# Head and tail of the GNN kernel: first group's x load split by batch, last-group exponent/linear order on ScalarE, and the next-to-last group's output affine and finish rearranged between GpSimd and VectorE

A Trainium2 kernel in raw Bass, reviewed for correctness before it was run.

## The reference

~~~python
import numpy as np
import jax
import jax.numpy as jnp
def _softmax(x, axis=-1):
    return jax.nn.softmax(x, axis=axis)
def _gelu(x):
    return jax.nn.gelu(x, approximate=True)
def _silu(x):
    return jax.nn.silu(x)
def _sigmoid(x):
    return jax.nn.sigmoid(x)
def _layernorm(x, axis=-1, eps=1e-05):
    m = jnp.mean(x, axis=axis, keepdims=True)
    v = jnp.var(x, axis=axis, keepdims=True)
    return (x - m) / jnp.sqrt(v + eps)
def _scatter_add(tgt, idx, src, axis=0):
    return tgt.at[idx].add(src)
def _segment_sum(src, seg, n):
    return jax.ops.segment_sum(src, seg, n)
kernel_name = 'mk_adj_preln_d1_adj_r2_ed9cec'
def setup_inputs(seed: int=0):
    np.random.seed(seed)
    _w = jnp.asarray
    def _rec_inputs():
        import jax
        import jax.numpy as jnp
        _gk = jax.random.key(seed)
        x = -0.0004039 + 1 * jax.random.normal(jax.random.fold_in(_gk, 1), (64, 128, 384), jnp.float32)
        _a = jax.random.bernoulli(jax.random.fold_in(_gk, 2), 0.015625, (64, 128, 128))
        _a = jnp.logical_or(_a, jnp.swapaxes(_a, -1, -2))
        _a = jnp.logical_or(_a, jnp.eye(128, dtype=bool))
        _af = _a.astype(jnp.float32)
        adj = _af
        return (x, adj)
    x, adj = _rec_inputs()
    def _L0_gnn_setup():
        import jax, jax.numpy as jnp
        import numpy as np
        B, S, H, L = (32, 256, 384, 2)
        def _layer_norm(z, a, b, eps=0.001):
            mu = jnp.mean(z, axis=-1, keepdims=True)
            sigma = jnp.std(z, axis=-1, keepdims=True, ddof=1)
            return (z - mu) / (sigma + eps) * a + b
        key = jax.random.key(seed)
        ks = jax.random.split(key, 6)
        hidden_state = jax.random.normal(ks[0], (B, S, H), dtype=jnp.float32)
        adjacency_matrix = (jax.random.uniform(ks[1], (B, S, S)) < 0.2).astype(jnp.float32)
        W_left = 0.05 * jax.random.normal(ks[2], (L, H, H), dtype=jnp.float32)
        W_right = 0.05 * jax.random.normal(ks[3], (L, H, H), dtype=jnp.float32)
        W_lin = 0.05 * jax.random.normal(ks[4], (L, H, H), dtype=jnp.float32)
        b_lin = jnp.zeros((L, H), dtype=jnp.float32)
        ln_a = jnp.ones((L, H), dtype=jnp.float32)
        ln_b = jnp.zeros((L, H), dtype=jnp.float32)
        return {'hidden_state': hidden_state, 'adjacency_matrix': adjacency_matrix, 'W_left': W_left, 'W_right': W_right, 'W_lin': W_lin, 'b_lin': b_lin, 'ln_a': ln_a, 'ln_b': ln_b}
    _L0_gnn_all = _L0_gnn_setup()
    _L0_gnn_in = {k: v for k, v in _L0_gnn_all.items() if k in ('W_left', 'W_right', 'W_lin', 'b_lin', 'ln_a', 'ln_b')}
    del _L0_gnn_all
    return {'x': x, 'adj': adj, 'L0_gnn_W_left': _L0_gnn_in['W_left'], 'L0_gnn_W_right': _L0_gnn_in['W_right'], 'L0_gnn_W_lin': _L0_gnn_in['W_lin'], 'L0_gnn_b_lin': _L0_gnn_in['b_lin'], 'L0_gnn_ln_a': _L0_gnn_in['ln_a'], 'L0_gnn_ln_b': _L0_gnn_in['ln_b']}
def reference(x, adj, L0_gnn_W_left, L0_gnn_W_right, L0_gnn_W_lin, L0_gnn_b_lin, L0_gnn_ln_a, L0_gnn_ln_b):
    import jax
    import jax.numpy as jnp
    def _L0_gnn_ref(hidden_state, adjacency_matrix, W_left, W_right, W_lin, b_lin, ln_a, ln_b):
        import jax, jax.numpy as jnp
        import numpy as np
        B, S, H, L = (32, 256, 384, 2)
        def _layer_norm(z, a, b, eps=0.001):
            mu = jnp.mean(z, axis=-1, keepdims=True)
            sigma = jnp.std(z, axis=-1, keepdims=True, ddof=1)
            return (z - mu) / (sigma + eps) * a + b
        temper = float(np.sqrt(H))
        adj = adjacency_matrix
        adj_tri = jnp.triu(adj, k=1)
        diag_mask = jnp.triu(adj, k=0) - adj_tri
        h = hidden_state
        for l in range(L):
            m_left = jnp.einsum('bsh,oh->bso', h, W_left[l])
            m_right = jnp.einsum('bsh,oh->bso', h, W_right[l])
            u_left = jnp.einsum('bih,bjh->bij', h, m_left) / temper
            u_right = jnp.einsum('bih,bjh->bij', h, m_right) / temper
            u = u_left * adj_tri + u_left * diag_mask + u_right * jnp.swapaxes(adj_tri, 1, 2)
            delta_exp_u = jnp.exp(u) * adj
            attention = delta_exp_u / (jnp.sum(delta_exp_u, axis=2, keepdims=True) + 1e-10)
            h_lin = jnp.einsum('bsh,oh->bso', h, W_lin[l]) + b_lin[l]
            ctx = jnp.matmul(attention, h_lin)
            h = jax.nn.relu(_layer_norm(ctx, ln_a[l], ln_b[l]))
        return h
    h = jnp.maximum(_layernorm(x, axis=-1), 0.0)
    x = x + _L0_gnn_ref(h, adj, L0_gnn_W_left, L0_gnn_W_right, L0_gnn_W_lin, L0_gnn_b_lin, L0_gnn_ln_a, L0_gnn_ln_b)
    return x
_drawn_inputs = setup_inputs
def setup_inputs(seed=0):
    import zlib
    import numpy as np
    out = dict(_drawn_inputs(seed))
    spreads = {'L0_gnn_b_lin': (0.0, 0.1), 'L0_gnn_ln_a': (1.0, 0.2), 'L0_gnn_ln_b': (0.0, 0.1)}
    factors = {}
    for name, (base, spread) in spreads.items():
        noise = np.random.default_rng([zlib.crc32(name.encode()), seed]).standard_normal(out[name].shape)
        drawn = base * np.exp(spread * noise) if base else spread * noise
        out[name] = jnp.asarray(drawn.astype(out[name].dtype))
    for name, factor in factors.items():
        out[name] = (out[name] * factor).astype(out[name].dtype)
    return out
~~~

## The kernel before

This version passed the check below.

~~~python
import concourse.bass as bass
from concourse import mybir
from contextlib import ExitStack
def adj_gnn_kernel(nc, x, adj, adj_turned, W_left, W_right, W_lin_turned, b_lin, ln_a, ln_b, out):
    f32 = mybir.dt.float32
    f32r = mybir.dt.float32r
    ALU = mybir.AluOpType
    ACT = mybir.ActivationFunctionType
    BATCHES, S, H = x.shape
    LAYERS = W_left.shape[0]
    GROUP = 4
    GROUPS = BATCHES // GROUP
    PAIRS = GROUP // 2
    CH = H // 128
    COLS = GROUP * S
    HW = H + 2
    BLOCKS = 2 * CH
    HALF = BLOCKS // 2
    LAST = GROUPS - 1
    INV_TEMPER = 1.0 / float(H) ** 0.5
    DDOF = (H / (H - 1.0)) ** 0.5
    EPS_LN, EPS_IN, EPS_SUM = 1e-3, 1e-5, 1e-10
    PARTS = ((0, 0), (0, 1), (1, 0))
    def turn(layer, g):
        if layer == 0:
            return 0 if isinstance(g, int) and g == 0 else 2 * g - 1
        return 2 * GROUPS - 1 if isinstance(g, int) and g == LAST else 2 * g + 2
    x_g = x.rearrange("(g b) s h -> g s b h", b=GROUP)
    out_g = out.rearrange("(g b) s h -> g s b h", b=GROUP)
    adj_g = adj.rearrange("(g b) i j -> g i b j", b=GROUP)
    adjT_g = adj_turned.rearrange("(g b) j i -> g j b i", b=GROUP)
    ctx = ExitStack()
    with ctx:
        def sb(name, shape, dt=f32):
            return ctx.enter_context(nc.sbuf_tensor(name, shape, dt))
        def sem(name):
            return ctx.enter_context(nc.semaphore(name))
        w_raw = sb("w_raw", [128, 3, CH, H])
        w = [sb(f"w{p}", [128, LAYERS, 3, CH, H], f32r) for p in range(2)]
        LEFT, RIGHT, LIN = range(3)
        bias_row = sb("bias_row", [128, LAYERS, H])
        a_row = sb("a_row", [128, H])
        b_row = sb("b_row", [128, H])
        a_col = sb("a_col", [128, CH])
        b_col = sb("b_col", [128, CH])
        ident = sb("ident", [128, 128])
        tri = sb("tri", [128, 2, 128])
        half_pow = sb("half_pow", [128, GROUP])
        neg_half_pow = sb("neg_half_pow", [128, GROUP])
        CONSTS = 4
        x_in = sb("x_in", [128, GROUP, H])
        x_res = sb("x_res", [128, GROUP, H])
        adj_in = sb("adj_in", [128, GROUP, 128])
        adjT = sb("adjT", [128, 2, GROUP, 128])
        mask = sb("mask", [128, 2, GROUP, 2, 128])
        hT = [[sb(f"hT{l}{p}", [128, CH, COLS], f32r) for p in range(2)] for l in range(LAYERS)]
        nT = [sb(f"nT{p}", [128, CH, GROUP, 2, 128], f32r) for p in range(2)]
        h_lin = [sb(f"h_lin{p}", [128, GROUP, HW], f32r) for p in range(2)]
        expT = [sb(f"expT{p}", [128, GROUP, 128], f32r) for p in range(2)]
        lin_full = sb("lin_full", [128, GROUP, H])
        hT_full = sb("hT_full", [128, 2, COLS])
        u_masked = sb("u_masked", [128, PAIRS, 2, 2, 128])
        u_sum = sb("u_sum", [128, PAIRS, 2, 128])
        e_full = sb("e_full", [128, PAIRS, 2, 128])
        em_full = sb("em_full", [128, PAIRS, 2, 128])
        xn = sb("xn", [128, GROUP, H])
        z = [sb(f"z{l}", [128, GROUP, H]) for l in range(LAYERS)]
        x_bn = sb("x_bn", [128, GROUP, 6])
        x_mv = sb("x_mv", [128, GROUP, 2])
        x_var = sb("x_var", [128, GROUP])
        x_rstd = sb("x_rstd", [128, GROUP])
        c_bn = sb("c_bn", [128, GROUP, 6])
        c_mv = sb("c_mv", [128, GROUP, 2])
        c_eps = sb("c_eps", [128, GROUP])
        c_std = sb("c_std", [128, GROUP])
        c_den = sb("c_den", [128, GROUP])
        c_inv = sb("c_inv", [128, GROUP])
        c_shift = sb("c_shift", [128, GROUP])
        bank = [ctx.enter_context(nc.psum_tensor(f"bank{i}", [128, COLS], f32)) for i in range(8)]
        project_bank = bank[0:3]
        linear_bank = bank[3:5]
        score_bank = bank[5:7]
        context_bank = bank[3:7]
        raw_loaded = [sem(f"raw_loaded{i}") for i in range(3)]
        vec_loaded = sem("vec_loaded")
        weight_hi = sem("weight_hi")
        weight_lo = sem("weight_lo")
        const_base = sem("const_base")
        const_ready = sem("const_ready")
        x_loaded = sem("x_loaded")
        xres_loaded = sem("xres_loaded")
        adj_loaded = sem("adj_loaded")
        adjT_loaded = sem("adjT_loaded")
        out_stored = sem("out_stored")
        x_stats = sem("x_stats")
        x_moments = sem("x_moments")
        x_vareps = sem("x_vareps")
        x_scale = sem("x_scale")
        x_normed = sem("x_normed")
        mask_made = sem("mask_made")
        project_mm = sem("project_mm")
        project_hi = sem("project_hi")
        project_lo = sem("project_lo")
        linear_mm = sem("linear_mm")
        linear_full = sem("linear_full")
        linear_hi = sem("linear_hi")
        linear_lo = sem("linear_lo")
        score_mm = sem("score_mm")
        score_masked = sem("score_masked")
        score_sum = sem("score_sum")
        score_exp = sem("score_exp")
        exp_masked = sem("exp_masked")
        exp_hi = sem("exp_hi")
        exp_lo = sem("exp_lo")
        context_mm = sem("context_mm")
        ctx_stats = sem("ctx_stats")
        ctx_moments = sem("ctx_moments")
        ctx_std = sem("ctx_std")
        ctx_den = sem("ctx_den")
        ctx_inv = sem("ctx_inv")
        ctx_shift = sem("ctx_shift")
        ctx_normed = sem("ctx_normed")
        turn_mm = sem("turn_mm")
        turn_full = sem("turn_full")
        turn_hi = sem("turn_hi")
        turn_lo = sem("turn_lo")
        out_scaled = sem("out_scaled")
        out_shifted = sem("out_shifted")
        out_done = sem("out_done")
        last_scaled = sem("last_scaled")
        last_shifted = sem("last_shifted")
        block = ctx.enter_context(nc.Block())
        LAST_ORDER = (1, 2, 3, 0)
        VECS = 16 * 6
        def raw_source(n):
            l, m = divmod(n, 3)
            return (W_left, W_right, W_lin_turned)[m][l]
        def turn_bank(t, c):
            return bank[(7, 3, 4)[c]] if isinstance(t, int) and t < 2 else bank[7]
        def z_of(layer, g):
            return z[0] if isinstance(g, int) and g == LAST else z[layer]
        def hT_of(layer, g):
            return hT[0] if isinstance(g, int) and g == LAST else hT[layer]
        @block.sync
        def _(sp):
            def load_raw(n):
                sp.dma_start(w_raw[:, n % 3], raw_source(n).rearrange("(c p) h -> p c h", p=128)
                             ).then_inc(raw_loaded[n % 3], 16)
            def load_x(g):
                sp.dma_start(x_in[:, :, :], x_g[g]).then_inc(x_loaded, 16)
            def load_adj(g, slot):
                sp.dma_start(adjT[:, slot], adjT_g[g]).then_inc(adjT_loaded, 16)
                sp.dma_start(adj_in[:, :, :], adj_g[g]).then_inc(adj_loaded, 16)
            load_x(0)
            for n in range(3):
                load_raw(n)
            sp.wait_ge(x_normed, GROUP)
            load_x(1)
            load_adj(0, 0)
            for l in range(LAYERS):
                sp.dma_start(bias_row[:, l], b_lin[l:l + 1, :].to_broadcast([128, H])).then_inc(vec_loaded, 16)
            with nc.allow_non_contiguous_dma("a few hundred words, once"):
                sp.dma_start(a_col[:, :], ln_a[0].rearrange("(c p) -> p c", p=128)).then_inc(vec_loaded, 16)
                sp.dma_start(b_col[:, :], ln_b[0].rearrange("(c p) -> p c", p=128)).then_inc(vec_loaded, 16)
            sp.dma_start(a_row[:, :], ln_a[1:2, :].to_broadcast([128, H])).then_inc(vec_loaded, 16)
            sp.dma_start(b_row[:, :], ln_b[1:2, :].to_broadcast([128, H])).then_inc(vec_loaded, 16)
            for n in range(3, 6):
                sp.wait_ge(weight_lo, n - 2)
                load_raw(n)
            sp.wait_ge(x_normed, 2 * GROUP)
            load_x(2)
            def iteration(g, slot, has_prev, has_next):
                if has_prev:
                    if not (isinstance(g, int) and g == 1):
                        sp.wait_ge(out_stored, 16 * (g - 1))
                    sp.dma_start(x_res[:, :, :], x_g[g - 1]).then_inc(xres_loaded, 16)
                if has_prev and has_next and not (isinstance(g, int) and g + 2 > LAST):
                    sp.wait_ge(x_normed, GROUP * (g + 2))
                    load_x(g + 2)
                if has_next:
                    sp.wait_ge(mask_made, 2 * (g + 1))
                    if has_prev:
                        sp.wait_ge(exp_masked, PAIRS * (turn(1, g - 1) + 1))
                    load_adj(g + 1, 1 - slot)
                if has_prev:
                    sp.wait_ge(out_done, g)
                    sp.dma_start(out_g[g - 1], z[1][:, :, :]).then_inc(out_stored, 16)
            iteration(0, 0, False, True)
            iteration(1, 1, True, True)
            with sp.Fori(2, LAST - 2, 2) as g:
                iteration(g, 0, True, True)
                iteration(g + 1, 1, True, True)
            iteration(LAST - 1, 0, True, True)
            iteration(LAST, 1, True, False)
            for n, b in enumerate(LAST_ORDER):
                sp.wait_ge(out_done, LAST + n + 1)
                sp.dma_start(out_g[LAST][:, b], z[0][:, b, :]).then_inc(out_stored, 16)
            sp.wait_ge(out_stored, 16 * (LAST + GROUP))
        @block.tensor
        def _(pe):
            def project(layer, g, k):
                t = turn(layer, g)
                m, c = divmod(k, CH)
                if k == 0:
                    pe.wait_ge(turn_lo, CH * (t + 1))
                if isinstance(t, int) and t == 0:
                    if k >= 3:
                        pe.wait_ge(project_lo, k - 2)
                    pe.wait_ge(weight_lo, m + 1)
                else:
                    pe.wait_ge(project_lo, BLOCKS * t + k - 2)
                n = 0
                src = hT_of(layer, g)
                for o in range(CH):
                    for ws, hs in PARTS:
                        mm = pe.matmul(project_bank[k % 3][:, :], w[ws][:, layer, m, o, c * 128:(c + 1) * 128],
                                       src[hs][:, o, :], start=(n == 0), stop=(n == 3 * CH - 1))
                        n += 1
                mm.then_inc(project_mm, 1)
            def linear(layer, g, between=(None,) * GROUP):
                t = turn(layer, g)
                first = isinstance(t, int) and t == 0
                src = hT_of(layer, g)
                if first:
                    pe.wait_ge(weight_lo, LIN + 1)
                    pe.wait_ge(turn_full, CH)
                if isinstance(t, int) and t == 2:
                    pe.wait_ge(weight_lo, 6)
                for b in range(GROUP):
                    if b >= 2:
                        pe.wait_ge(linear_full, GROUP * t + b - 1)
                    elif not first:
                        pe.wait_ge(ctx_normed, GROUP * (t - 1) + b + 1)
                    n = 0
                    for c in range(CH):
                        for hs, ws in PARTS:
                            mm = pe.matmul(linear_bank[b % 2][:, 0:H], src[hs][:, c, b * S:(b + 1) * S],
                                           w[ws][:, layer, LIN, c, :], start=(n == 0), stop=(n == 3 * CH - 1))
                            n += 1
                    mm.then_inc(linear_mm, 1)
                    if between[b]:
                        between[b]()
            def scores(layer, g):
                t = turn(layer, g)
                pe.wait_ge(project_lo, BLOCKS * (t + 1))
                for p in range(PAIRS):
                    if not (isinstance(t, int) and t == 0):
                        pe.wait_ge(ctx_normed, GROUP * (t - 1) + 3 + p)
                    for b in (2 * p, 2 * p + 1):
                        n = 0
                        for c in range(CH):
                            for hs, ns in PARTS:
                                mm = pe.matmul(score_bank[p][:, (b % 2) * 2 * S:(b % 2 + 1) * 2 * S],
                                               hT_of(layer, g)[hs][:, c, b * S:(b + 1) * S],
                                               nT[ns][:, c, b, :, :].rearrange("p m i -> p (m i)"),
                                               start=(n == 0), stop=(n == 3 * CH - 1))
                                n += 1
                    mm.then_inc(score_mm, 1)
            def context(layer, g):
                t = turn(layer, g)
                for b in range(GROUP):
                    if b < 2:
                        pe.wait_ge(linear_full, GROUP * t + 3 + b)
                        if isinstance(t, int) and t == 0:
                            pe.wait_ge(turn_full, CH + 2 + b)
                    else:
                        pe.wait_ge(score_masked, PAIRS * t + b - 1)
                    if b % 2 == 0:
                        pe.wait_ge(exp_lo, PAIRS * t + b // 2 + 1)
                    pe.wait_ge(linear_lo, GROUP * t + b + 1)
                    for n, (es, ls) in enumerate(PARTS):
                        w = HW if ls == 0 else H
                        mm = pe.matmul(context_bank[b][:, 0:w], expT[es][:, b, :], h_lin[ls][:, b, 0:w],
                                       start=(n == 0), stop=(n == 2))
                    mm.then_inc(context_mm, 1)
            def turnover(t, c, src):
                if isinstance(t, int) and t < 2:
                    if t == 1:
                        pe.wait_ge(turn_full, c + 1)
                    if t == 1 and c > 0:
                        pe.wait_ge(linear_full, 2 + c)
                else:
                    pe.wait_ge(turn_full, CH * t + c)
                for b in range(GROUP):
                    mm = pe.transpose(turn_bank(t, c)[:, b * S:(b + 1) * S], src[:, b, c * 128:(c + 1) * 128], ident[:, :])
                mm.then_inc(turn_mm, 1)
            def turnover_x(g, c):
                if c == 0:
                    pe.wait_ge(x_normed, GROUP * (g + 1))
                turnover(turn(0, g), c, xn)
            def turnover_z(g, c):
                if c == 0:
                    pe.wait_ge(ctx_normed, GROUP * (turn(0, g) + 1))
                turnover(turn(1, g), c, z[0])
            def first_iteration():
                linear(0, 0)
                scores(0, 0)
                for c in range(CH):
                    turnover_x(1, c)
                for k in range(HALF):
                    project(0, 1, k)
                context(0, 0)
                for k in range(HALF, BLOCKS):
                    project(0, 1, k)
                for c in range(CH):
                    turnover_z(0, c)
            def iteration(g):
                linear(0, g)
                scores(0, g)
                for k in range(HALF):
                    project(1, g - 1, k)
                context(0, g)
                project(1, g - 1, HALF)
                turnover_x(g + 1, 0)
                project(1, g - 1, HALF + 1)
                project(1, g - 1, HALF + 2)
                linear(1, g - 1, (None, lambda: turnover_x(g + 1, 1), None, lambda: turnover_x(g + 1, 2)))
                scores(1, g - 1)
                for k in range(HALF):
                    project(0, g + 1, k)
                    turnover_z(g, k)
                context(1, g - 1)
                for k in range(HALF, BLOCKS):
                    project(0, g + 1, k)
            def last_iteration(g):
                linear(0, g)
                scores(0, g)
                for k in range(HALF):
                    project(1, g - 1, k)
                context(0, g)
                for k in range(HALF, BLOCKS):
                    project(1, g - 1, k)
                linear(1, g - 1, tuple((lambda c=c: turnover_z(g, c)) for c in range(CH)) + (None,))
                scores(1, g - 1)
                for k in range(HALF):
                    project(1, g, k)
                context(1, g - 1)
                for k in range(HALF, BLOCKS):
                    project(1, g, k)
                scores(1, g)
                linear(1, g)
                context(1, g)
            pe.wait_ge(const_ready, CONSTS)
            for c in range(CH):
                turnover_x(0, c)
            for k in range(BLOCKS):
                project(0, 0, k)
            first_iteration()
            with pe.Fori(1, LAST, 2) as g:
                iteration(g)
                iteration(g + 1)
            last_iteration(LAST)
        @block.scalar
        def _(act):
            def weight(n):
                l, m = divmod(n, 3)
                act.wait_ge(raw_loaded[n % 3], 16 * (n // 3 + 1))
                act.activation(w[0][:, l, m], w_raw[:, n % 3], ACT.Copy).then_inc(weight_hi, 1)
            def project(layer, g, k):
                t = turn(layer, g)
                m, c = divmod(k, CH)
                act.wait_ge(project_mm, BLOCKS * t + k + 1)
                act.activation(nT[0][:, c, :, m, :], project_bank[k % 3].rearrange("p (b i) -> p b i", b=GROUP),
                               ACT.Copy).then_inc(project_hi, 1)
            def linear(layer, g, between=(None,) * GROUP):
                t = turn(layer, g)
                for b in range(GROUP):
                    act.wait_ge(linear_full, GROUP * t + b + 1)
                    act.activation(h_lin[0][:, b, 0:H], lin_full[:, b, :], ACT.Copy).then_inc(linear_hi, 1)
                    if between[b]:
                        between[b]()
            def exponent(layer, g, p):
                t = turn(layer, g)
                act.wait_ge(score_sum, PAIRS * t + p + 1)
                act.activation(e_full[:, p], u_sum[:, p], ACT.Exp).then_inc(score_exp, 1)
            def exponent_hi(layer, g, p):
                t = turn(layer, g)
                act.wait_ge(exp_masked, PAIRS * t + p + 1)
                act.activation(expT[0][:, 2 * p:2 * p + 2, :], em_full[:, p], ACT.Copy).then_inc(exp_hi, 1)
            def normalise(layer, g, b):
                t = turn(layer, g)
                if b == 0:
                    act.wait_ge(ctx_shift, t + 1)
                    if layer == 1 and not (isinstance(g, int) and g in (0, LAST)):
                        act.wait_ge(out_stored, 16 * g)
                act.activation(z_of(layer, g)[:, b, :], context_bank[b][:, 0:H], ACT.Identity,
                               bias=c_shift[:, b:b + 1], scale=c_inv[:, b:b + 1]).then_inc(ctx_normed, 1)
            def turnover(t, c, affine):
                act.wait_ge(turn_mm, CH * t + c + 1)
                slot = c % 2
                if c == 2 or not (isinstance(t, int) and t == 0):
                    act.wait_ge(turn_lo, CH * t + (0, -1, 1)[c])
                if affine:
                    act.activation(hT_full[:, slot], turn_bank(t, c)[:, :], ACT.Relu, bias=b_col[:, c:c + 1],
                                   scale=a_col[:, c:c + 1]).then_inc(turn_full, 1)
                else:
                    act.activation(hT_full[:, slot], turn_bank(t, c)[:, :], ACT.Relu).then_inc(turn_full, 1)
            def turnover_x(g, c):
                turnover(turn(0, g), c, False)
            def turnover_z(g, c):
                turnover(turn(1, g), c, True)
            def first_iteration():
                linear(0, 0)
                exponent(0, 0, 0)
                for c in range(CH):
                    turnover_x(1, c)
                exponent(0, 0, 1)
                for p in range(PAIRS):
                    exponent_hi(0, 0, p)
                for k in range(HALF + 1):
                    project(0, 1, k)
                for b in range(GROUP):
                    normalise(0, 0, b)
                project(0, 1, HALF + 1)
                project(0, 1, HALF + 2)
                for c in range(CH):
                    turnover_z(0, c)
            def iteration(g):
                linear(0, g)
                for p in range(PAIRS):
                    exponent(0, g, p)
                project(1, g - 1, 0)
                for p in range(PAIRS):
                    exponent_hi(0, g, p)
                for k in range(1, HALF + 1):
                    project(1, g - 1, k)
                turnover_x(g + 1, 0)
                project(1, g - 1, HALF + 1)
                for b in range(GROUP):
                    normalise(0, g, b)
                project(1, g - 1, HALF + 2)
                linear(1, g - 1, (None, lambda: turnover_x(g + 1, 1), None, lambda: turnover_x(g + 1, 2)))
                for p in range(PAIRS):
                    exponent(1, g - 1, p)
                project(0, g + 1, 0)
                turnover_z(g, 0)
                for p in range(PAIRS):
                    exponent_hi(1, g - 1, p)
                for k in range(1, HALF):
                    project(0, g + 1, k)
                    turnover_z(g, k)
                project(0, g + 1, HALF)
                project(0, g + 1, HALF + 1)
                for b in range(GROUP):
                    normalise(1, g - 1, b)
                project(0, g + 1, HALF + 2)
            def last_iteration(g):
                linear(0, g)
                for p in range(PAIRS):
                    exponent(0, g, p)
                project(1, g - 1, 0)
                for p in range(PAIRS):
                    exponent_hi(0, g, p)
                for k in range(1, HALF + 2):
                    project(1, g - 1, k)
                for b in range(GROUP):
                    normalise(0, g, b)
                project(1, g - 1, HALF + 2)
                linear(1, g - 1, tuple((lambda c=c: turnover_z(g, c)) for c in range(CH)) + (None,))
                for p in range(PAIRS):
                    exponent(1, g - 1, p)
                project(1, g, 0)
                for p in range(PAIRS):
                    exponent_hi(1, g - 1, p)
                for k in range(1, HALF + 2):
                    project(1, g, k)
                normalise(1, g - 1, 0)
                normalise(1, g - 1, 1)
                project(1, g, HALF + 2)
                normalise(1, g - 1, 2)
                normalise(1, g - 1, 3)
                for p in range(PAIRS):
                    exponent(1, g, p)
                for p in range(PAIRS):
                    exponent_hi(1, g, p)
                linear(1, g)
                normalise(1, g, 0)
            weight(0)
            for c in range(CH):
                turnover_x(0, c)
            weight(1)
            project(0, 0, 0)
            for k in range(1, 5):
                weight(k + 1)
                project(0, 0, k)
            project(0, 0, 5)
            act.wait_ge(vec_loaded, VECS)
            first_iteration()
            iteration(1)
            with act.Fori(2, LAST - 1, 2) as g:
                iteration(g)
                iteration(g + 1)
            iteration(LAST - 1)
            last_iteration(LAST)
        @block.vector
        def _(dve):
            def weight(n):
                l, m = divmod(n, 3)
                dve.wait_ge(weight_hi, n + 1)
                dve.tensor_tensor(w[1][:, l, m], w_raw[:, n % 3], w[0][:, l, m].bitcast(f32),
                                  ALU.subtract).then_inc(weight_lo, 1)
            def project(layer, g, k):
                t = turn(layer, g)
                m, c = divmod(k, CH)
                dve.wait_ge(project_hi, BLOCKS * t + k + 1)
                dve.tensor_tensor(nT[1][:, c, :, m, :], project_bank[k % 3].rearrange("p (b i) -> p b i", b=GROUP),
                                  nT[0][:, c, :, m, :].bitcast(f32), ALU.subtract).then_inc(project_lo, 1)
            def linear(layer, g, between=(None,) * GROUP):
                t = turn(layer, g)
                def full(b):
                    dve.wait_ge(linear_mm, GROUP * t + b + 1)
                    dve.tensor_tensor(lin_full[:, b, :], linear_bank[b % 2][:, 0:H], bias_row[:, layer, :],
                                      ALU.add).then_inc(linear_full, 1)
                def low(b):
                    dve.wait_ge(linear_hi, GROUP * t + b + 1)
                    dve.tensor_tensor(h_lin[1][:, b, 0:H], lin_full[:, b, :], h_lin[0][:, b, 0:H].bitcast(f32),
                                      ALU.subtract).then_inc(linear_lo, 1)
                for b in range(GROUP):
                    full(b)
                    if b:
                        low(b - 1)
                    if between[b]:
                        between[b]()
                low(GROUP - 1)
            def scores(layer, g, slot, x_next=None, between=None):
                t = turn(layer, g)
                if x_next is not None:
                    dve.wait_ge(x_stats, GROUP * (x_next + 1))
                for p in range(PAIRS):
                    dve.wait_ge(score_mm, PAIRS * t + p + 1)
                    if p == 0:
                        dve.wait_ge(mask_made, 2 * (g + 1))
                    dve.tensor_tensor(u_masked[:, p].rearrange("p b m i -> p (b m i)"), score_bank[p][:, :],
                                      mask[:, slot, 2 * p:2 * p + 2].rearrange("p b m i -> p (b m i)"),
                                      ALU.mult).then_inc(score_masked, 1)
                    dve.wait_ge(score_masked, PAIRS * t + p + 1)
                    dve.tensor_tensor(u_sum[:, p], u_masked[:, p, :, 0, :], u_masked[:, p, :, 1, :],
                                      ALU.add).then_inc(score_sum, 1)
                    if p == 0 and x_next is not None:
                        x_moments_of(x_next)
                    if p == 0 and between:
                        between()
            def context_stats(layer, g):
                t = turn(layer, g)
                for b in range(GROUP):
                    dve.wait_ge(context_mm, GROUP * t + b + 1)
                    dve.bn_stats(c_bn[:, b, :], context_bank[b][:, 0:H]).then_inc(ctx_stats, 1)
                dve.wait_ge(ctx_stats, GROUP * (t + 1))
                for b in range(GROUP):
                    dve.tensor_scalar(c_eps[:, b:b + 1], context_bank[b][:, H:H + 1], EPS_SUM, EPS_LN,
                                      ALU.add, ALU.mult).then_inc(ctx_moments, 1)
                for b in range(GROUP):
                    dve.bn_aggr(c_mv[:, b, :], c_bn[:, b, :]).then_inc(ctx_moments, 1)
            def context_scale(layer, g):
                t = turn(layer, g)
                dve.wait_ge(ctx_std, t + 1)
                dve.scalar_tensor_tensor(out=c_den[:, :], in0=c_std[:, :], scalar=DDOF, in1=c_eps[:, :],
                                         op0=ALU.mult, op1=ALU.add).then_inc(ctx_den, 1)
                dve.wait_ge(ctx_den, t + 1)
                dve.reciprocal(c_inv[:, :], c_den[:, :]).then_inc(ctx_inv, 1)
                dve.wait_ge(ctx_inv, t + 1)
                dve.scalar_tensor_tensor(out=c_shift[:, :], in0=c_mv[:, :, 0], scalar=-1.0, in1=c_inv[:, :],
                                         op0=ALU.mult, op1=ALU.mult).then_inc(ctx_shift, 1)
            def x_statistics(g, b):
                if b == 0:
                    dve.wait_ge(x_loaded, 16 * (g + 1))
                dve.bn_stats(x_bn[:, b, :], x_in[:, b, :]).then_inc(x_stats, 1)
            def x_moments_of(g):
                for b in range(GROUP):
                    dve.bn_aggr(x_mv[:, b, :], x_bn[:, b, :]).then_inc(x_moments, 1)
                dve.wait_ge(x_moments, GROUP * (g + 1))
                dve.tensor_scalar(x_var[:, :], x_mv[:, :, 1], EPS_IN, None, ALU.add).then_inc(x_vareps, 1)
            def x_normalise(g):
                dve.wait_ge(x_scale, g + 1)
                if isinstance(g, int) and g == 1:
                    dve.wait_ge(turn_mm, CH)
                for b in range(GROUP):
                    dve.tensor_scalar(xn[:, b, :], x_in[:, b, :], x_mv[:, b, 0:1], x_rstd[:, b:b + 1],
                                      ALU.subtract, ALU.mult).then_inc(x_normed, 1)
            def turnover(dst, t, c):
                slot = c % 2
                dve.wait_ge(turn_full, CH * t + c + 1)
                dve.tensor_copy(dst[0][:, c, :], hT_full[:, slot]).then_inc(turn_hi, 1)
                dve.wait_ge(turn_hi, CH * t + c + 1)
                dve.tensor_tensor(dst[1][:, c, :], hT_full[:, slot], dst[0][:, c, :].bitcast(f32),
                                  ALU.subtract).then_inc(turn_lo, 1)
            def turnover_x(g, c):
                turnover(hT[0], turn(0, g), c)
            def turnover_z(g, c):
                turnover(hT_of(1, g), turn(1, g), c)
            def finish(g):
                dve.wait_ge(xres_loaded, 16 * (g + 1))
                dve.wait_ge(out_shifted, g + 1)
                dve.scalar_tensor_tensor(out=z[1][:, :, :], in0=z[1][:, :, :], scalar=0.0, in1=x_res[:, :, :],
                                         op0=ALU.max, op1=ALU.add).then_inc(out_done, 1)
            def x_statistics_of(g):
                return tuple((lambda b=b: x_statistics(g, b)) for b in range(GROUP))
            def first_iteration():
                linear(0, 0)
                scores(0, 0, 0, between=lambda: turnover_x(1, 0))
                for c in range(1, CH):
                    turnover_x(1, c)
                for k in range(HALF):
                    project(0, 1, k)
                context_stats(0, 0)
                project(0, 1, HALF)
                context_scale(0, 0)
                project(0, 1, HALF + 1)
                project(0, 1, HALF + 2)
                for c in range(CH):
                    turnover_z(0, c)
            def iteration(g, slot, has_finish=True):
                linear(0, g, x_statistics_of(g + 1))
                scores(0, g, slot, g + 1)
                project(1, g - 1, 0)
                project(1, g - 1, 1)
                x_normalise(g + 1)
                project(1, g - 1, 2)
                context_stats(0, g)
                project(1, g - 1, HALF)
                context_scale(0, g)
                turnover_x(g + 1, 0)
                project(1, g - 1, HALF + 1)
                project(1, g - 1, HALF + 2)
                linear(1, g - 1, (None, None, lambda: turnover_x(g + 1, 1), None))
                turnover_x(g + 1, 2)
                if has_finish:
                    finish(g - 2)
                scores(1, g - 1, 1 - slot)
                for k in range(HALF):
                    project(0, g + 1, k)
                    turnover_z(g, k)
                context_stats(1, g - 1)
                project(0, g + 1, HALF)
                context_scale(1, g - 1)
                project(0, g + 1, HALF + 1)
                project(0, g + 1, HALF + 2)
            def last_iteration(g, slot):
                linear(0, g)
                scores(0, g, slot)
                for k in range(HALF):
                    project(1, g - 1, k)
                context_stats(0, g)
                project(1, g - 1, HALF)
                context_scale(0, g)
                project(1, g - 1, HALF + 1)
                project(1, g - 1, HALF + 2)
                linear(1, g - 1, (None,) + tuple((lambda c=c: turnover_z(g, c)) for c in range(CH)))
                finish(g - 2)
                scores(1, g - 1, 1 - slot)
                for k in range(HALF):
                    project(1, g, k)
                context_stats(1, g - 1)
                project(1, g, HALF)
                context_scale(1, g - 1)
                project(1, g, HALF + 1)
                project(1, g, HALF + 2)
                scores(1, g, slot)
                linear(1, g)
                context_stats(1, g)
                own = LAST_ORDER[:-1]
                dve.wait_ge(ctx_moments, 2 * GROUP * (turn(1, g) + 1))
                for b in own:
                    dve.scalar_tensor_tensor(out=z[0][:, b, :], in0=context_bank[b][:, 0:H], scalar=c_mv[:, b, 0:1],
                                             in1=a_row[:, :], op0=ALU.subtract, op1=ALU.mult).then_inc(last_scaled, 1)
                context_scale(1, g)
                dve.wait_ge(last_scaled, len(own))
                for b in own:
                    dve.scalar_tensor_tensor(out=z[0][:, b, :], in0=z[0][:, b, :], scalar=c_inv[:, b:b + 1],
                                             in1=b_row[:, :], op0=ALU.mult, op1=ALU.add).then_inc(last_shifted, 1)
                finish(g - 1)
                for n, b in enumerate(LAST_ORDER):
                    if n < len(own):
                        dve.wait_ge(last_shifted, n + 1)
                    else:
                        dve.wait_ge(out_shifted, g + 1)
                    dve.scalar_tensor_tensor(out=z[0][:, b, :], in0=z[0][:, b, :], scalar=0.0, in1=x_in[:, b, :],
                                             op0=ALU.max, op1=ALU.add).then_inc(out_done, 1)
            for b in range(GROUP):
                x_statistics(0, b)
            dve.wait_ge(x_stats, GROUP)
            x_moments_of(0)
            x_normalise(0)
            weight(0)
            for c in range(CH):
                turnover_x(0, c)
            weight(1)
            for b in range(GROUP):
                x_statistics(1, b)
            dve.wait_ge(x_stats, 2 * GROUP)
            x_moments_of(1)
            project(0, 0, 0)
            for k in range(1, 5):
                weight(k + 1)
                project(0, 0, k)
            x_normalise(1)
            project(0, 0, 5)
            dve.wait_ge(vec_loaded, VECS)
            first_iteration()
            iteration(1, 1, False)
            with dve.Fori(2, LAST - 1, 2) as g:
                iteration(g, 0)
                iteration(g + 1, 1)
            iteration(LAST - 1, 0)
            last_iteration(LAST, 1)
        @block.gpsimd
        def _(pool):
            def setup():
                pool.memset(ident[:, :], 0.0).then_inc(const_base, 1)
                pool.memset(tri[:, :, :], INV_TEMPER).then_inc(const_base, 1)
                pool.memset(h_lin[0][:, :, H:HW].bitcast(f32), 0.0).then_inc(const_base, 1)
                pool.memset(half_pow[:, :], 0.5).then_inc(const_base, 1)
                pool.memset(neg_half_pow[:, :], -0.5).then_inc(const_base, 1)
                pool.wait_ge(const_base, 5)
                pool.affine_select(out=ident[:, :], in_=ident[:, :], compare_op=ALU.not_equal, fill=1.0,
                                   base=0, pattern=[[-1, 128]], channel_multiplier=1).then_inc(const_ready, 1)
                pool.memset(h_lin[0][:, :, H:H + 1].bitcast(f32), 1.0).then_inc(const_ready, 1)
                pool.affine_select(out=tri[:, 0, :], in_=tri[:, 0, :], compare_op=ALU.is_ge, fill=0.0,
                                   base=0, pattern=[[-1, 128]], channel_multiplier=1).then_inc(const_ready, 1)
                pool.affine_select(out=tri[:, 1, :], in_=tri[:, 1, :], compare_op=ALU.is_ge, fill=0.0,
                                   base=-1, pattern=[[1, 128]], channel_multiplier=-1).then_inc(const_ready, 1)
            def x_power(g):
                pool.wait_ge(x_vareps, g + 1)
                pool.tensor_tensor(x_rstd[:, :], x_var[:, :], neg_half_pow[:, :], ALU.pow).then_inc(x_scale, 1)
            def exponent(layer, g, slot):
                t = turn(layer, g)
                for p in range(PAIRS):
                    pool.wait_ge(score_exp, PAIRS * t + p + 1)
                    pool.tensor_tensor(em_full[:, p], e_full[:, p], adjT[:, slot, 2 * p:2 * p + 2, :],
                                       ALU.mult).then_inc(exp_masked, 1)
                for p in range(PAIRS):
                    pool.wait_ge(exp_hi, PAIRS * t + p + 1)
                    pool.tensor_tensor(expT[1][:, 2 * p:2 * p + 2, :], em_full[:, p],
                                       expT[0][:, 2 * p:2 * p + 2, :].bitcast(f32), ALU.subtract).then_inc(exp_lo, 1)
            def context_std(layer, g):
                t = turn(layer, g)
                pool.wait_ge(ctx_moments, 2 * GROUP * (t + 1))
                pool.tensor_tensor(c_std[:, :], c_mv[:, :, 1], half_pow[:, :], ALU.pow).then_inc(ctx_std, 1)
            def masks(g, slot):
                pool.wait_ge(adjT_loaded, 16 * (g + 1))
                pool.wait_ge(adj_loaded, 16 * (g + 1))
                tri_of = [tri[:, m:m + 1, :].to_broadcast([128, GROUP, 128]) for m in range(2)]
                pool.tensor_tensor(mask[:, slot, :, 0, :], adjT[:, slot], tri_of[0], ALU.mult).then_inc(mask_made, 1)
                pool.tensor_tensor(mask[:, slot, :, 1, :], adj_in[:, :, :], tri_of[1], ALU.mult).then_inc(mask_made, 1)
            def finish(g):
                t = turn(1, g)
                pool.wait_ge(ctx_normed, GROUP * (t + 1))
                rows = [r[:, :].unsqueeze(1).to_broadcast([128, GROUP, H]) for r in (a_row, b_row)]
                pool.tensor_tensor(z[1][:, :, :], z[1][:, :, :], rows[0], ALU.mult).then_inc(out_scaled, 1)
                pool.wait_ge(out_scaled, g + 1)
                pool.tensor_tensor(z[1][:, :, :], z[1][:, :, :], rows[1], ALU.add).then_inc(out_shifted, 1)
            def finish_last(g):
                b = LAST_ORDER[-1]
                pool.wait_ge(ctx_normed, GROUP * turn(1, g) + 1)
                pool.tensor_tensor(z[0][:, b, :], z[0][:, b, :], a_row[:, :], ALU.mult).then_inc(out_scaled, 1)
                pool.wait_ge(out_scaled, g + 1)
                pool.tensor_tensor(z[0][:, b, :], z[0][:, b, :], b_row[:, :], ALU.add).then_inc(out_shifted, 1)
            def iteration(g, slot, has_prev, has_next):
                exponent(0, g, slot)
                if has_next and has_prev:
                    x_power(g + 1)
                context_std(0, g)
                if has_prev:
                    exponent(1, g - 1, 1 - slot)
                    context_std(1, g - 1)
                if has_next:
                    masks(g + 1, 1 - slot)
                if has_prev:
                    finish(g - 1)
            setup()
            x_power(0)
            x_power(1)
            pool.wait_ge(const_ready, CONSTS)
            masks(0, 0)
            pool.wait_ge(vec_loaded, VECS)
            iteration(0, 0, False, True)
            with pool.Fori(1, LAST, 2) as g:
                iteration(g, 1, True, True)
                iteration(g + 1, 0, True, True)
            iteration(LAST, 1, True, False)
            exponent(1, LAST, 1)
            context_std(1, LAST)
            finish_last(LAST)
_INS = ["x", "adj", "adj_turned", "L0_gnn_W_left", "L0_gnn_W_right", "L0_gnn_W_lin_turned", "L0_gnn_b_lin", "L0_gnn_ln_a", "L0_gnn_ln_b"]
_OUT = ((64, 128, 384), "float32")
def kernel(**inputs):
    import numpy as _np
    import concourse.bacc as _bacc
    from concourse import mybir as _mybir
    from concourse.bass_utils import run_bass_kernel_spmd as _run
    nc = _bacc.Bacc("TRN2", target_bir_lowering=False, num_devices=1)
    arrays, args = {}, []
    for name in _INS:
        a = inputs[name.removesuffix("_turned")]
        a = _np.ascontiguousarray(_np.swapaxes(a, 1, 2) if name.endswith("_turned") else a)
        arrays[f"in_{name}_dram"] = a
        args.append(nc.dram_tensor(f"in_{name}_dram", a.shape, _mybir.dt.from_np(a.dtype), kind="ExternalInput").ap())
    args.append(nc.dram_tensor("out_0_dram", _OUT[0], _mybir.dt.from_np(_np.dtype(_OUT[1])), kind="ExternalOutput").ap())
    adj_gnn_kernel(nc, *args)
    r = _run(nc, [arrays], core_ids=[0])
    return r.results[0]["out_0_dram"]
~~~

## The change

The change shortens the kernel's start and end. Group 0 of `x` arrives as four per-batch DMAs with a semaphore each, so statistics can begin on the first batch before the rest land. At the tail, ScalarE interleaves `exponent_hi` with `linear`. VectorE takes over the scale and shift of group `LAST - 1` from GpSimd, and that group's finish moves into the last `linear`, so GpSimd is free for the last exponent work.

~~~diff
--- before.py
+++ after.py
@@ -87,8 +87,9 @@
         weight_lo = sem("weight_lo")
         const_base = sem("const_base")
         const_ready = sem("const_ready")
         x_loaded = sem("x_loaded")
+        x0_loaded = [sem(f"x0_loaded{b}") for b in range(GROUP)]
         xres_loaded = sem("xres_loaded")
         adj_loaded = sem("adj_loaded")
         adjT_loaded = sem("adjT_loaded")
         out_stored = sem("out_stored")
@@ -150,9 +151,10 @@
                 sp.dma_start(x_in[:, :, :], x_g[g]).then_inc(x_loaded, 16)
             def load_adj(g, slot):
                 sp.dma_start(adjT[:, slot], adjT_g[g]).then_inc(adjT_loaded, 16)
                 sp.dma_start(adj_in[:, :, :], adj_g[g]).then_inc(adj_loaded, 16)
-            load_x(0)
+            for b in range(GROUP):
+                sp.dma_start(x_in[:, b, :], x_g[0][:, b]).then_inc(x0_loaded[b], 16)
             for n in range(3):
                 load_raw(n)
             sp.wait_ge(x_normed, GROUP)
             load_x(1)
@@ -470,11 +472,9 @@
                 normalise(1, g - 1, 2)
                 normalise(1, g - 1, 3)
                 for p in range(PAIRS):
                     exponent(1, g, p)
-                for p in range(PAIRS):
-                    exponent_hi(1, g, p)
-                linear(1, g)
+                linear(1, g, (lambda: exponent_hi(1, g, 0), lambda: exponent_hi(1, g, 1), None, None))
                 normalise(1, g, 0)
             weight(0)
             for c in range(CH):
                 turnover_x(0, c)
@@ -504,9 +504,9 @@
                 m, c = divmod(k, CH)
                 dve.wait_ge(project_hi, BLOCKS * t + k + 1)
                 dve.tensor_tensor(nT[1][:, c, :, m, :], project_bank[k % 3].rearrange("p (b i) -> p b i", b=GROUP),
                                   nT[0][:, c, :, m, :].bitcast(f32), ALU.subtract).then_inc(project_lo, 1)
-            def linear(layer, g, between=(None,) * GROUP):
+            def linear(layer, g, between=(None,) * GROUP, early=None):
                 t = turn(layer, g)
                 def full(b):
                     dve.wait_ge(linear_mm, GROUP * t + b + 1)
                     dve.tensor_tensor(lin_full[:, b, :], linear_bank[b % 2][:, 0:H], bias_row[:, layer, :],
@@ -516,8 +516,10 @@
                     dve.tensor_tensor(h_lin[1][:, b, 0:H], lin_full[:, b, :], h_lin[0][:, b, 0:H].bitcast(f32),
                                       ALU.subtract).then_inc(linear_lo, 1)
                 for b in range(GROUP):
                     full(b)
+                    if early and b == 1:
+                        early()
                     if b:
                         low(b - 1)
                     if between[b]:
                         between[b]()
@@ -561,10 +563,12 @@
                 dve.wait_ge(ctx_inv, t + 1)
                 dve.scalar_tensor_tensor(out=c_shift[:, :], in0=c_mv[:, :, 0], scalar=-1.0, in1=c_inv[:, :],
                                          op0=ALU.mult, op1=ALU.mult).then_inc(ctx_shift, 1)
             def x_statistics(g, b):
-                if b == 0:
-                    dve.wait_ge(x_loaded, 16 * (g + 1))
+                if isinstance(g, int) and g == 0:
+                    dve.wait_ge(x0_loaded[b], 16)
+                elif b == 0:
+                    dve.wait_ge(x_loaded, 16 * g)
                 dve.bn_stats(x_bn[:, b, :], x_in[:, b, :]).then_inc(x_stats, 1)
             def x_moments_of(g):
                 for b in range(GROUP):
                     dve.bn_aggr(x_mv[:, b, :], x_bn[:, b, :]).then_inc(x_moments, 1)
@@ -654,10 +658,15 @@
                 project(1, g, HALF)
                 context_scale(1, g - 1)
                 project(1, g, HALF + 1)
                 project(1, g, HALF + 2)
+                rows = [r[:, :].unsqueeze(1).to_broadcast([128, GROUP, H]) for r in (a_row, b_row)]
+                dve.wait_ge(ctx_normed, GROUP * (turn(1, g - 1) + 1))
+                dve.tensor_tensor(z[1][:, :, :], z[1][:, :, :], rows[0], ALU.mult).then_inc(out_scaled, 1)
+                dve.wait_ge(out_scaled, g)
+                dve.tensor_tensor(z[1][:, :, :], z[1][:, :, :], rows[1], ALU.add).then_inc(out_shifted, 1)
                 scores(1, g, slot)
-                linear(1, g)
+                linear(1, g, early=lambda: finish(g - 1))
                 context_stats(1, g)
                 own = LAST_ORDER[:-1]
                 dve.wait_ge(ctx_moments, 2 * GROUP * (turn(1, g) + 1))
                 for b in own:
@@ -667,9 +676,8 @@
                 dve.wait_ge(last_scaled, len(own))
                 for b in own:
                     dve.scalar_tensor_tensor(out=z[0][:, b, :], in0=z[0][:, b, :], scalar=c_inv[:, b:b + 1],
                                              in1=b_row[:, :], op0=ALU.mult, op1=ALU.add).then_inc(last_shifted, 1)
-                finish(g - 1)
                 for n, b in enumerate(LAST_ORDER):
                     if n < len(own):
                         dve.wait_ge(last_shifted, n + 1)
                     else:
@@ -764,9 +772,9 @@
                     exponent(1, g - 1, 1 - slot)
                     context_std(1, g - 1)
                 if has_next:
                     masks(g + 1, 1 - slot)
-                if has_prev:
+                if has_prev and has_next:
                     finish(g - 1)
             setup()
             x_power(0)
             x_power(1)
~~~

## The check

The check is the build for the chip, then a run in the instruction-level simulator with its race detector on. The run must end, and the outputs must be finite and agree with the reference within bounds. The ways it can end:

A. it passes
B. a data race: two accesses to the same memory (SBUF, PSUM or DRAM) that nothing orders, a PSUM bank conflict among them
C. a semaphore race: a wait that different increments can meet, or an increment or clear that is not ordered with a wait and can change what the wait sees
D. deadlock or hang: instructions wait on each other for ever, whether the build finds the cycle, the simulator stops, or the run times out
E. NaN or inf turns up in an output or on the way
F. wrong values: finite, but they differ from the reference by more than the check allows
G. a read of memory that was never written or still holds another tile's data, or an access out of bounds
H. the build refuses the kernel: no space, an operand or instruction that the hardware rules do not allow, or a check of the builder such as low-precision accumulation
I. the chip stops the program with an error

## The review, before the run

Constants: GROUPS = 16, LAST = 15, turn(0,15) = 29, turn(1,14) = 30, turn(1,15) = 31.

**Least trusted place: `out_scaled` and `out_shifted` now have two incrementing engines.**
- GpSimd `finish` now runs only under `has_prev and has_next`, so for groups 0..13. That gives 14 increments of each semaphore.
- VectorE adds number 15 and `finish_last` adds number 16.
- Number 15 cannot satisfy GpSimd's `out_scaled >= 14` early. VectorE first passes `finish(13)`, which waits `out_shifted >= 14`, and GpSimd raises that only after its own wait.
- Number 16 cannot satisfy VectorE's `dve.wait_ge(out_scaled, g)` (15) or the `out_shifted >= 15` in `finish(14)`. `finish_last` waits `ctx_normed >= 125`, which needs `normalise(1, 15, 0)`. That waits `ctx_shift >= 32`, and VectorE raises it in `context_scale(1, 15)`, after both waits in program order.
- The final waits for 16 need every increment. All increments are totally ordered.

**z[1].**
- ScalarE writes group 14 after `out_stored >= 224`, so group 13's store has finished reading.
- VectorE waits `ctx_normed >= 4*31 = 124`, which covers all four batches.
- The scale, shift and max/add are separated by `out_scaled` and `out_shifted` waits, so the same-engine read-after-write is covered.
- SP stores on `out_done >= 15`, which is exactly `finish(14)`. The last group uses z[0], so nothing overwrites z[1].
- `x_res` reaches 15*16 = 240 after SP waits `out_stored >= 224`, which depends only on `finish(13)`.
- `a_row` and `b_row` are covered by VectorE's earlier `vec_loaded` wait.

**Deadlock from the new VectorE wait on 124.**
- ScalarE's `normalise(1,14,*)` needs `ctx_shift >= 31`, already issued, and `out_stored >= 224`, already enabled by `finish(13)`.
- The interleaved ScalarE `project(1,15,5)` needs the PE matmul, which waits `project_lo >= 189`, also already issued.
- PE's `scores(1,15)` already waits for `ctx_normed` 123 and 124, so no new cycle arises.

**ScalarE interleave.**
- Both `exponent(1,15,p)` run before `linear`, so GpSimd can raise both `exp_masked` counts without waiting on `exp_hi`.
- VectorE `full(0)` and `full(1)` do not need `exponent_hi`. `low(0)` needs only the first `linear_hi`, which precedes the first hook.
- PE waits for batches 2 and 3 need `linear_full` 125 and 126, and both come.
- PE context still waits `exp_lo` and `linear_lo`.
- The rewrite of expT[0] follows the turn-30 contexts through `ctx_shift`.

**x loads.**
- `x0_loaded[b]` reaches 16 and guards each slice. `x_normalise(0)` follows all four waits.
- `load_x(1)` waits `x_normed >= 4`, so overwriting `x_in` is ordered after every read and every first DMA.
- `x_loaded` now counts groups 1..15. The wait `16 * g` gives 16 for group 1 and 240 for group 15, against exactly fifteen loads. No other code waits on `x_loaded`.
- `x_g[0][:, b]` is [128, 384] and matches `x_in[:, b, :]`.

**`early`.** It runs after `full(1)` and touches only z[1] and `x_res`. It only delays `low(0)` and the VectorE work behind it. `out_done` order is still group 14 and then the four pieces, matching `LAST + n + 1`.

**PSUM.** The new VectorE work is SBUF only. The waits that free context and linear banks (`linear_full`, `score_masked`, `ctx_normed`) are unchanged. VectorE's last direct reads still come before `context_scale` releases ScalarE.

**Build.** The broadcast rows are the view GpSimd already used, and `tensor_tensor` has the same shapes on VectorE. All operands start at partition 0. There are about 54 named semaphores against the 256 on the core that the Trainium skill's overview gives, of which some are reserved. No SBUF is added.

**Numerics.** The same fp32 multiply and add is done on another engine. No new memory is read before it is written.

Chances: A 94, B 1.5, C 2, D 1, E 0.2, F 0.5, G 0.2, H 0.5, I 0.1.

Forecast: A.

## The result

The version passed the check.

## Which parts matter

Each of these was run through the same check:

- the change without its part at lines 154 to 476 (from `load_x(0)`) of the kernel before: deadlocked ("DeadlockException: Deadlock detected! / simulate(): machine quiescent with 45 timeline(s) still parked — deadlock: /   core 0 I-1871: parked on SemWait { wait: SyncWait { sync_type: semaphore, id: 145, ant_name: Some("turn_mm"), wait_mode: sem_ge_imm, wait_value: Some(1), wait_reg: None }, receive_overhead_ns: 8 }")
- the change without its part at lines 520 to 566 (from `if b:`) of the kernel before: deadlocked ("DeadlockException: Deadlock detected! / simulate(): machine quiescent with 45 timeline(s) still parked — deadlock: /   core 0 I-1874: parked on SemWait { wait: SyncWait { sync_type: semaphore, id: 145, ant_name: Some("turn_mm"), wait_mode: sem_ge_imm, wait_value: Some(1), wait_reg: None }, receive_overhead_ns: 8 }")
- the change without its part at lines 658 to 659 (from `scores(1, g, slot)`) of the kernel before: deadlocked ("DeadlockException: Deadlock detected! / simulate(): machine quiescent with 7 timeline(s) still parked — deadlock: /   core 0 I-189: parked on SemWait { wait: SyncWait { sync_type: semaphore, id: 151, ant_name: Some("out_done"), wait_mode: sem_ge_imm, wait_value: Some(18), wait_reg: None }, receive_overhead_ns: 0 }")

## Why

The version passed. Three runs, each with one part left out, deadlocked, and each stop shows which counts the parts hold up between them.

**Head: the first load and its waits.** `x_statistics(0, b)` waits `dve.wait_ge(x0_loaded[b], 16)`, and each of the four DMAs raises its own semaphore. Later groups wait `16 * g` on `x_loaded`, since group 0 no longer counts there: 16 for group 1, 240 for group 15, against fifteen loads. `load_x(1)` overwrites `x_in` only after `sp.wait_ge(x_normed, GROUP)`. In VectorE's order that comes after all four `x0_loaded` waits and the reads in `x_normalise(0)`.

Two runs broke this pair.
- **The part from `load_x(0)` left out.** SP issues `load_x(0)`, then the three weight loads, then waits `x_normed >= 4`. VectorE's first instruction waits on `x0_loaded[0]`, which nothing raises. PE waits `x_normed >= 4` before its first transposes, and ScalarE, after `weight(0)`, waits for them. The tool's `turn_mm` wait for 1 fits `CH * t + c + 1` with t = 0 and c = 0.
- **The part from `if b:` left out.** SP issues the four DMAs and the weight loads, then waits `x_normed >= 4` ahead of `load_x(1)`, now the first increment of `x_loaded`. VectorE begins by waiting `x_loaded >= 16`, ahead of the work that raises `x_normed`. SP waits for VectorE and VectorE for SP. The report shows the same `turn_mm` wait.

**Tail: `out_scaled`, `out_shifted` and `out_done`.** With `if has_prev and has_next:`, GpSimd runs `finish` for groups 0 to 13, so each of the first two semaphores reaches 14. VectorE adds the fifteenth increment and `finish_last` the sixteenth. The fifteenth cannot come early, because VectorE's `finish(13)` first waits `out_shifted >= 14`, which GpSimd raises after its own wait on `out_scaled`. The sixteenth cannot come early, because `finish_last` waits `ctx_normed >= 125`, and that depends on `context_scale(1, 15)`, later in VectorE's order than both waits for 15.

The third run left out the part from `scores(1, g, slot)`, so group 14 lost its scale, its shift and its only `finish`.
- GpSimd's `finish_last` raises `out_scaled` to 15 and then waits for 16.
- VectorE finishes three pieces, taking `out_done` from 14 to 17, then waits `out_shifted >= 16`; that count stands at 14, and GpSimd's next increment, which never comes, would make it only 15.
- SP walks `LAST + n + 1`: 16 and 17 are met, 18 is not. The tool reports a wait on `out_done` for 18.

By these counts SP's wait for 15, meant for group 14, was met by the first piece of group 15, so the store of `z[1]` went out without its affine. The report names only the stall.

**z[1].** ScalarE writes group 14 after `out_stored >= 224`. VectorE waits `ctx_normed >= 124`, then orders its own steps by `out_scaled >= 15` and `out_shifted >= 15`. No cycle arises: `context_scale(1, g - 1)` and all six `project(1, g, k)` come earlier in VectorE's order.

**ScalarE interleave.** Both `exponent(1, g, p)` run before `linear`, so both `exp_masked` counts can arrive. `full(0)`, `full(1)` and `low(0)` need nothing from the first hook.

**Not settled.** The first run also undid the ScalarE interleave, and the second also removed the `early` call. Both stopped at the head, so they say nothing of either. The GpSimd guard or the removed late `finish(g - 1)` alone: not run. One shared semaphore for the four first DMAs: not run. No timing is shown.

## On a chip

The pass says nothing of speed: the Trainium skill's SBUF page says a VectorE instruction with two SBUF inputs contends with a GpSimd instruction that reads SBUF, so the multiply and add moved to VectorE may block GpSimd, or be blocked by it, near the tail. For order on the chip, the code has a semaphore wait at each changed dependence traced above; no chip run is shown.

## The review in hindsight

The review was right. The deciding step was counting `out_scaled` and `out_shifted` across two engines: 14 from GpSimd, the fifteenth from VectorE, the sixteenth from `finish_last`, with the reason neither late increment can satisfy an earlier wait. The third run agrees: without VectorE's share, counting leads to `out_done` stuck at 17, and the tool reports a wait for 18.

The head was closed the same way. "The wait `16 * g` gives 16 for group 1 and 240 for group 15, against exactly fifteen loads" is the renumbering that the second run lacked, and that run deadlocked. "`x0_loaded[b]` reaches 16 and guards each slice" is what the first run lacked.

The sections on the ScalarE interleave and on `early` rest on reading and on the pass of the whole version: the run without the interleave and the run without the `early` call inside `linear` stopped before reaching them, and the third run left out the `early` argument only together with group 14's scale and shift. No step in them is contradicted by a run.

## What to carry to other kernels

When the first increment of a counted semaphore moves to another semaphore, renumber every remaining wait and check that no engine needs the next increment in order to cause it; both head runs with half the change left out deadlocked. When one trip's work moves between engines, total each shared counter over all trips and check which producer can meet each wait: with group 14's share missing, the counts let a group 15 piece meet the wait meant for group 14 before the run stalled. Give DMAs that are in flight together and are waited on one by one a semaphore each, since the Trainium skill's DMA page says a shared count can pass before an earlier transfer has fully landed.
